# A change to a kernel

A Trainium2 kernel in raw Bass. Each change is traced through the code before it is run; then its result is given, and at the end why.

## The inputs

From the reference program:

~~~python
kernel_name = 'mk_seq_preln_d1_jaxref_r4_237fb2'
~~~

The reference program's inputs, by name, type and shape:

~~~text
L0_attn_x: float32 [4, 1024, 256]
L0_attn_wq: float32 [256, 1024]
L0_attn_wk_down: float32 [256, 64]
L0_attn_wv_down: float32 [256, 64]
L0_attn_wk_up: float32 [32, 128]
L0_attn_wv_up: float32 [32, 128]
L0_attn_wo: float32 [1024, 256]
L0_ffn_attn_mask: bool [1024, 1024]
L0_ffn_Wg: float32 [256, 16]
L0_ffn_Wq: float32 [16, 256, 64]
L0_ffn_bq: float32 [16, 64]
L0_ffn_Wkv: float32 [16, 256, 128]
L0_ffn_bkv: float32 [16, 128]
L0_ffn_Wo: float32 [16, 64, 256]
L0_ffn_bo: float32 [256]
L0_ffn_ln_g: float32 [256]
L0_ffn_ln_b: float32 [256]
~~~

## The kernel

This version passes the check below. Parts that the changes do not touch are left out, as marked.

~~~python
from contextlib import ExitStack
import concourse.bass as bass
from concourse import mybir
B, T, D = 4, 1024, 256
NH, NKV, DH, DL = 8, 2, 128, 32
HG = NH // NKV
P = 128
TT = T // P
CH = 512
NC = T // CH
CT = CH // P
ND = D // P
KS = 3 * DL
KM = KS + 2
EPS = 1e-5
SCALE = DH ** -0.5
MASKED = -(2.0 ** 126)
TILES = [(c, kt) for c in range(NC) for kt in range(CT * (c + 1))]
NE = len(TILES)
def first_query(c, kt):
    return max(0, kt - CT * c) * P
def st_units():
    out = []
    for e, (c, kt) in enumerate(TILES):
        per = max(1, CH // (CH - first_query(c, kt)))
        per = 4 if per >= 4 else per
        out += [(e, h, per) for h in range(0, HG, per)]
    return out
ST = st_units()
NST = len(ST)
ST_END = [1 + max(n for n, u in enumerate(ST) if u[0] == e) for e in range(NE)]
def mx_units():
    out = []
    for t in range(TT):
        w = (t % CT + 1) * P
        per = HG if HG * w <= 2 * CH else 2
        out += [(t, h, per, 1, w) for h in range(0, HG, per)]
        if t >= CT:
            out += [(t, h, 2, 0, CH) for h in range(0, HG, 2)]
    return out
MX = mx_units()
NMX = len(MX)
MX_C0 = sum(u[0] < CT for u in MX)
MX_AT = [1, 1, 2, 1, 2, 2, 2, 2, 2, 2, 1, 2]
MX_AT_FIRST = [4, 4, 2, 3, 2, 3, 3, 3, 2, 2, 1, 1]
MX_EARLY = 4
def mx_beside(kind, g, e):
    if kind == LAST and g == 1:
        return []
    if kind == FIRST and g == 0:
        todo = [(0, n) for n in range(MX_C0 + MX_EARLY, NMX)] + [(1, n) for n in range(NMX)]
        at = MX_AT_FIRST
    else:
        todo, at = [(1, n) for n in range(NMX)], MX_AT
    return todo[sum(at[:e]):sum(at[:e + 1])]
def mx_share(left, part):
    return (len(left) if part == 3 else 1) if left and part != 1 else 0
FIRST, MID, LAST = 0, 1, 2
assert sum(MX_AT_FIRST) == 2 * NMX - MX_C0 - MX_EARLY
assert sum(MX_AT) == NMX and NMX % 2 == 0 and NST % 2 == 0 and NE == 12
USES_START = ["xT0", "xT1", "k0", "wq0", "qa0", "xT2", "xT3", "k1", "qa1", "wq1", "qb0", "v", "m0", "qb1", "wo"]
WINDOW0 = [["", "xT0"], ["m1", "sum1"], ["sT1", "xT1"], ["rT1", ""], ["f2", "xT2"], ["f3", "m0"],
# ... lines 63 to 65 left out
WINDOW0_FIRST = [["", ""], ["", "xT0"], ["", "xT1"], ["m1", "xT2"], ["", "xT3"], ["sum0", ""],
                 ["sT0", "m0"], ["rT0", "k0"], ["", "qa0"], ["", "k1"], ["", "qa1"], ["", ""]]
def without(window, *names):
    return [["" if u in names else u for u in uses] for uses in window]
USES_AT = {
    FIRST: [WINDOW0_FIRST, WINDOW1],
    MID: [WINDOW0, WINDOW1],
    LAST: [without(WINDOW0, "xT0", "xT1", "xT2", "xT3", "k0", "k1", "qa0", "qa1"),
           without(WINDOW1, "qb0", "qb1", "v", "m0")],
}
USES_END = ["sum1", "sT1", "rT1", "f2", "f3"]
NORM1_AT = [(e, part) for e in range(4) for part in (0, 2)]
POOL_AT = {1: [("clear", 1), ("clear", 2), ("add", 1, 0, 2)],
           3: [("clear", 3), ("add", 1, 2, HG), ("add", 3, 0, HG)],
           5: [("add", 5, 0, HG)],
           7: [("clear", 8), ("add", 7, 0, 2)],
           9: [("clear", 9), ("add", 7, 2, HG)],
           11: [("clear", 10), ("clear", 11), ("add", 9, 0, HG), ("clear", NE), ("add", 11, 0, HG)]}
HALF_AT = (2, 3)
BIAS_AT = 1
SCALE_AT, ADD_AT = (4, 0), (5, 0)
RSQRT1_AT, RSQRT0_AT = 6, 9
NORMAL_AT = 4
def program(nc, x_d, wq_d, wkd_d, wvd_d, up_d, wo_d, lng_d, lnb_d, out_d):
    F, R = mybir.dt.float32, mybir.dt.float32r
    ACT, ALU, AX = mybir.ActivationFunctionType, mybir.AluOpType, mybir.AxisListType
    with ExitStack() as ctx:
        def sb(name, shape, dtype=F):
            return ctx.enter_context(nc.sbuf_tensor(name, shape, dtype))
        def ps(name, shape, dtype=F):
            return ctx.enter_context(nc.psum_tensor(name, shape, dtype))
        def sem(name):
            return ctx.enter_context(nc.semaphore(name))
        ident = sb("ident", [P, P])
        ident_r = sb("ident_r", [P, P], R)
        mask_r = sb("mask_r", [P, HG, P], R)
        ones = sb("ones", [P, DL])
        minus_half = sb("minus_half", [P, TT])
        lng = sb("lng", [P, D])
        lnb = sb("lnb", [P, D])
        wqk = sb("wqk", [P, ND, NH * DL])
        wkd = sb("wkd", [P, ND, NKV * DL])
        wvd = sb("wvd", [P, ND, NKV * DL])
        wvo = sb("wvo", [P, NKV, D])
        upT = sb("upT", [P, 2, DL])
        x = sb("x", [P, B, TT, D])
        xn = sb("xn", [P, TT, D])
        xnT = sb("xnT", [P, ND, T])
        q_hi = sb("q_hi", [P, T], R)
        q_lo = sb("q_lo", [P, T], R)
        k_hi = sb("k_hi", [NKV * DL, T], R)
        k_lo = sb("k_lo", [NKV * DL, T], R)
        v_both = sb("v_both", [P, TT, NKV * DL])
        qs = [sb(f"qs{g}", [KM, NC, HG, CH], R) for g in range(NKV)]
        ks = [sb(f"ks{g}", [KM, T], R) for g in range(NKV)]
        v = [sb(f"v{g}", [P, TT, DL]) for g in range(NKV)]
        pr = sb("pr", [P, 8, HG, CH])
        u_raw = sb("u_raw", [P, CH])
        s_raw = sb("s_raw", [P, CH])
# ... lines 125 to 130 left out
        mx_lo = sb("mx_lo", [HG * CT, P], R)
        st1 = sb("st1", [P, B, TT, 6])
        mv1 = sb("mv1", [P, B, TT, 2])
        var1 = sb("var1", [P, TT])
        neg = sb("neg", [P, TT])
        neg2 = sb("neg2", [P, CT])
        rstd1 = sb("rstd1", [P, B, TT])
        shift1 = sb("shift1", [P, B, TT])
        st2 = sb("st2", [P, CT, 6])
        mv2 = sb("mv2", [P, CT, 2])
        var2 = sb("var2", [P, CT])
        rstd2 = sb("rstd2", [P, CT])
        shift2 = sb("shift2", [P, CT])
        x1b = sb("x1b", [P, CT, D])
        y = sb("y", [P, CT, D])
        mask = y[:, 0, 0:P]
        wo_in = pr[:, 1, :, :].rearrange("p a b -> p (a b)").rearrange("p (h n) -> p h n", h=NH)
        wqT = pr[:, 2, :, :].rearrange("p a b -> p (a b)").rearrange("p (h n) -> p h n", h=NH)
        mx_ps = [ps(f"mx_ps{i}", [P, 2 * CH]) for i in range(2)]
        st_ps = [ps(f"st_ps{i}", [P, CH]) for i in range(2)]
        u_ps = ps("u_ps", [P, CH])
        sh_ps = ps("sh_ps", [P, CH])
        start_ps = [sh_ps, st_ps[0], st_ps[1], u_ps]
        weights_in = sem("weights_in")
        wq_in = sem("wq_in")
        wo_loaded = sem("wo_loaded")
        ln_in = sem("ln_in")
        x0_in = [sem(f"x0_in{i}") for i in range(2 * NC)]
        x_in = [sem(f"x_in{b}") for b in range(1, B)]
        const_step = sem("const_step")
        consts_ready = sem("consts_ready")
        sh_full = sem("sh_full")
        sh_read = sem("sh_read")
        start_read = [sem(f"start_read{i}") for i in range(4)]
        hi_ready = sem("hi_ready")
        mx_full = sem("mx_full")
        mx_free = sem("mx_free")
        mx_hi_ready = sem("mx_hi_ready")
        max_ready = sem("max_ready")
        rows_in = sem("rows_in")
        st_full = sem("st_full")
        exp_done = sem("exp_done")
        diag_done = sem("diag_done")
        pair_done = sem("pair_done")
        pv_done = sem("pv_done")
        u_read = sem("u_read")
        wide_ready = sem("wide_ready")
        u_ready = sem("u_ready")
        v_ready = sem("v_ready")
        qstack_in = [[sem(f"qstack_in{g}{c}") for c in range(NC)] for g in range(NKV)]
        kstack_in = [[sem(f"kstack_in{g}{c}") for c in range(NC)] for g in range(NKV)]
        stats_step = sem("stats_step")
        stats_ready = sem("stats_ready")
        pool_step = sem("pool_step")
        rstd1_ready = sem("rstd1_ready")
# ... lines 186 to 198 left out
        def flat(table):
            return [name for e in range(NE) for name in table[e] if name]
        def wait_apart(eng, *waits):
            for s, v in waits:
                eng.wait_ge(s, v)
                eng.sem_inc(carrier, 1)
        PV_AHEAD, PAIRS_AHEAD, U_AHEAD = 3, 2, 1
        def pv_count(w, tiles):
            return w * NE + (PV_AHEAD + tiles)
        def pair_count(w, pairs):
            return w * (NE // 2) + (PAIRS_AHEAD + pairs)
        def u_count(w, chunks):
            return w * NC + (U_AHEAD + chunks)
        def y_count(b, chunks):
            return b * NC + chunks
        def uses_of(kind):
            return sum(len(flat(USES_AT[kind][g])) for g in range(NKV))
        def uses_before(b):
            if isinstance(b, int) and b == 0:
                return 0
            return (b - 1) * uses_of(MID) + uses_of(FIRST)
        def start_bank(name):
            return start_ps[USES_START.index(name) % len(start_ps)]
        def start_sem(name):
            return start_read[USES_START.index(name) % len(start_ps)]
        def start_full(name):
            return USES_START.index(name) + 1
        def wait_start(eng, name):
            eng.wait_ge(start_sem(name), USES_START.index(name) // len(start_ps) + 1)
        def sh_fills(n):
            return n + (len(USES_START) + 1)
        def use_no(b, g, kind, name):
            before = len(flat(USES_AT[kind][0])) if g else 0
            return uses_before(b) + (before + flat(USES_AT[kind][g]).index(name))
        USES_ALL = uses_before(B - 1) + uses_of(LAST)
        def m0_use(w):
            b, g = divmod(w - 1, NKV)
            return use_no(b, g, FIRST if b == 0 else LAST if b == B - 1 else MID, "m0")
        def sum0_before(b, g, kind):
            if g:
                return use_no(b, 0, kind, "sum0")
            names = flat(USES_AT[MID][1])
            return uses_before(b) - (len(names) - names.index("sum0"))
        def row_of(w, c, part):
            return (qs[w % NKV][KS + part:KS + part + 1, c, :, :].rearrange("p h q -> p (h q)")
                    .rearrange("p (r q) -> p r q", q=P).bitcast(F))
        block = ctx.enter_context(nc.Block())
        @block.sync
        def _(sp):
# ... lines 248 to 251 left out
            def load_x(b):
                sp.dma_start(x[:, b, :, :], x_d[b].rearrange("(t p) d -> p t d", p=P)).then_inc(x_in[b - 1], 16)
# ... lines 254 to 266 left out
            def stack_lo(*pieces):
                for kind, g, c in pieces:
                    s = slice(c * CH, (c + 1) * CH)
                    if kind == "k":
                        sp.dma_start(ks[g][DL:2 * DL, s].bitcast(F), k_lo[g * DL:(g + 1) * DL, s].bitcast(F)
                                     ).then_inc(kstack_in[g][c], 16)
                    else:
                        sp.dma_start(qs[g][2 * DL:3 * DL, c, :, :].bitcast(F), q_lo[:, s].bitcast(F)
                                     ).then_inc(qstack_in[g][c], 16)
# ... lines 276 to 291 left out
            stack_lo(("k", 1, 1), ("q", 1, 1))
            sp.dma_start(lng[:, :], lng_d[None, :].to_broadcast([P, D])).then_inc(ln_in, 16)
            sp.dma_start(lnb[:, :], lnb_d[None, :].to_broadcast([P, D])).then_inc(ln_in, 16)
            for b in range(2, B):
                load_x(b)
            def batch(b, kind):
                w = b * 2
                put_rows(w, 1, use_no(b, 0, kind, "m1"))
                put_rows(w + 1, 0, use_no(b, 0, kind, "m0"))
                if kind != FIRST:
                    put(b - 1, 0)
                if kind == LAST:
                    put_rows(w + 1, 1, use_no(b, 1, kind, "m1"))
                    put(b - 1, 1)
                    return
                sp.wait_ge(st_full, w * NST + ST_END[7])
                stack_hi(b + 1, ("k", 0, 0), ("q", 0, 0))
                sp.wait_ge(sh_read, use_no(b, 0, kind, "k0") + 1)
                stack_lo(("k", 0, 0))
                sp.wait_ge(sh_read, use_no(b, 0, kind, "qa0") + 1)
                stack_lo(("q", 0, 0))
                sp.wait_ge(st_full, w * NST + NST)
                stack_hi(b + 1, ("k", 0, 1), ("q", 0, 1))
                sp.wait_ge(sh_read, use_no(b, 0, kind, "k1") + 1)
                stack_lo(("k", 0, 1))
                sp.wait_ge(sh_read, use_no(b, 0, kind, "qa1") + 1)
                stack_lo(("q", 0, 1))
                put_rows(w + 1, 1, use_no(b, 1, kind, "m1"))
                put_rows(w + 2, 0, use_no(b, 1, kind, "m0"))
                if kind != FIRST:
                    put(b - 1, 1)
                sp.wait_ge(st_full, w * NST + (NST + ST_END[7]))
                stack_hi(b + 1, ("q", 1, 0), ("k", 1, 0))
                sp.wait_ge(sh_read, use_no(b, 1, kind, "qb0") + 1)
                stack_lo(("q", 1, 0), ("k", 1, 0))
                sp.wait_ge(st_full, w * NST + 2 * NST)
                stack_hi(b + 1, ("q", 1, 1), ("k", 1, 1))
                sp.wait_ge(sh_read, use_no(b, 1, kind, "qb1") + 1)
                stack_lo(("q", 1, 1), ("k", 1, 1))
            def put_rows(w, c, n):
                sp.wait_ge(mx_hi_ready, w * NC + c + 1)
                sp.dma_start(row_of(w, c, 0), mx_hi[:, :].bitcast(F)).then_inc(rows_in, 16)
                sp.wait_ge(sh_read, n + 1)
                sp.dma_start(row_of(w, c, 1), mx_lo[:, :].bitcast(F)).then_inc(rows_in, 16)
            def put(b, c):
                sp.wait_ge(y_ready, y_count(b, c + 1))
                sp.dma_start(out_d.rearrange("b (c t p) d -> b c p t d", c=NC, p=P)[b, c], y[:, :, :]
                             ).then_inc(out_done, 16)
            batch(0, FIRST)
            for b in range(1, B - 1):
                batch(b, MID)
            batch(B - 1, LAST)
            put(B - 1, 0)
            put(B - 1, 1)
            sp.wait_ge(out_done, 16 * y_count(B, 0))
        @block.tensor
        def _(pe):
            def shared(n):
                if isinstance(n, int) and n == 0:
                    wait_start(pe, USES_START[(len(USES_START) - 1) // 4 * 4])
                else:
                    pe.wait_ge(sh_read, n)
            def starting(name):
                i = USES_START.index(name)
                if i >= len(start_ps):
                    wait_start(pe, USES_START[i - len(start_ps)])
            def st(w, g, n):
                e, h0, nh = ST[n]
                c, kt = TILES[e]
                off = first_query(c, kt)
                width = CH - off
                if n == 0 or ST[n - 1][0] != e:
                    if kt == 0:
                        pe.wait_ge(rows_in, w * 64 + 32 * (c + 1))
                if not (isinstance(w, int) and w == 0 and n < 2):
                    pe.wait_ge(exp_done, w * NST + (n - 1))
                nc.tensor.matmul(st_ps[n % 2][:, 0:nh * width], ks[g][0:KM, kt * P:(kt + 1) * P],
                                 qs[g][0:KM, c, h0:h0 + nh, off:CH], start=True, stop=True).then_inc(st_full, 1)
            def mx(w, bb, g, n):
                t, h0, nh, own, width = MX[n]
                if n == 0:
                    pe.wait_ge(qstack_in[g][0], (bb + 1) * 16 * 3)
                    pe.wait_ge(kstack_in[g][0], (bb + 1) * 16 * 3)
                if n == MX_C0:
                    pe.wait_ge(qstack_in[g][1], (bb + 1) * 16 * 3)
                    pe.wait_ge(kstack_in[g][1], (bb + 1) * 16 * 3)
                if not (isinstance(w, int) and w == 0 and n < 2):
                    pe.wait_ge(mx_free, w * NMX + (n - 1))
                pitch = 2 * CH // nh if width * nh > CH else width
                k0 = (t // CT) * CH if own else 0
                bank = mx_ps[n % 2]
                together = max(1, CH // pitch) if own else 1
                for i0 in range(0, nh, together):
                    heads = range(i0, i0 + together)
                    for i in heads:
                        last = nc.tensor.matmul(bank[:, i * pitch:i * pitch + width],
                                                qs[g][0:KS, t // CT, h0 + i, t % CT * P:(t % CT + 1) * P],
                                                ks[g][0:KS, k0:k0 + width], start=i == i0, stop=not own)
                    if own:
                        diagonals = bank[:, i0 * pitch:(i0 + together) * pitch].rearrange(
                            "p (h k) -> p h k", h=together)[:, :, width - P:width]
                        last = nc.tensor.matmul(diagonals, ident_r[:, :], mask_r[:, 0:together, :], start=False, stop=True)
                last.then_inc(mx_full, 1)
            def pv(w, g, e):
                c, kt = TILES[e]
                off = first_query(c, kt)
                slot = e // 2 if e % 2 == 0 else 6 + (e // 2) % 2
                if e == 0:
                    pe.wait_ge(v_ready, w + 1)
                if kt == 0 and not (isinstance(w, int) and w == 0 and c == 0):
                    pe.wait_ge(u_read, u_count(w, c))
                if kt >= CT * c:
                    pe.wait_ge(diag_done, w * TT + (kt + 1))
                else:
                    pe.wait_ge(exp_done, w * NST + ST_END[e])
                for h in range(HG):
                    last = nc.tensor.matmul(u_ps[h * DL:(h + 1) * DL, off:CH], v[g][:, kt, :],
                                            pr[:, slot, h, off:CH], start=kt == 0, stop=kt == CT * (c + 1) - 1)
                last.then_inc(pv_done, 1)
            def sums(w, c):
                pairs = [e for e in range(0, NE, 2) if TILES[e][0] == c]
                for e in pairs:
                    off = first_query(*TILES[e])
                    pe.wait_ge(pair_done, pair_count(w, e // 2 + 1))
                    for h in range(HG):
                        last = nc.tensor.matmul(sh_ps[h * DL:(h + 1) * DL, off:CH], ones[:, :],
                                                pr[:, e // 2, h, off:CH], start=e == pairs[0], stop=e == pairs[-1])
                return last
            def fill(name, n, w, wn, nb):
                bank = sh_ps
                if n is None:
                    starting(name)
                    bank = start_bank(name)
                else:
                    shared(n)
                c = int(name[-1]) if name[-1].isdigit() else 0
                kind = name.rstrip("0123456789")
                if kind == "xT":
                    pe.wait_ge(xn_ready, nb * TT + (2 * c + 2))
                    for i in range(2):
                        for d in range(ND):
                            j = 2 * i + d
                            last = nc.tensor.transpose(bank[:, j * P:(j + 1) * P],
                                                       xn[:, 2 * c + i, d * P:(d + 1) * P], ident[:, :])
                elif kind == "k":
                    if n is None:
                        pe.wait_ge(weights_in, 3 * 16)
                        wait_start(pe, f"xT{2 * c}")
                        wait_start(pe, f"xT{2 * c + 1}")
                    for d in range(ND):
                        last = nc.tensor.matmul(bank[0:NKV * DL, :], wkd[:, d, :],
                                                xnT[:, d, c * CH:(c + 1) * CH], start=d == 0, stop=d == ND - 1)
                elif kind in ("qa", "qb"):
                    if n is None:
                        wait_start(pe, "wq0" if kind == "qa" else "wq1")
                    for d in range(ND):
                        gq = 0 if kind == "qa" else 1
                        last = nc.tensor.matmul(bank[:, :], wqk[:, d, gq * P:(gq + 1) * P],
                                                xnT[:, d, c * CH:(c + 1) * CH], start=d == 0, stop=d == ND - 1)
                elif kind == "v":
                    for t in range(TT):
                        for d in range(ND):
                            last = nc.tensor.matmul(bank[:, t * NKV * DL:(t + 1) * NKV * DL],
                                                    xnT[:, d, t * P:(t + 1) * P], wvd[:, d, :],
                                                    start=d == 0, stop=d == ND - 1)
                elif kind == "m":
                    if c == 0:
                        pe.wait_ge(mx_free, wn * NMX + MX_C0)
                        m = mx_part[:, 0, 1, :, :]
                    else:
                        pe.wait_ge(max_ready, w + 1)
                        m = mx_all[:, :, :]
                    last = nc.tensor.transpose(bank[0:HG * CT, 0:P], m.rearrange("p h t -> p (h t)"), ident[:, :])
                elif kind == "sum":
                    last = sums(w - c, c)
                elif kind == "sT":
                    for t in range(CT):
                        last = nc.tensor.transpose(bank[:, t * P:(t + 1) * P], s_raw[:, t * P:(t + 1) * P],
                                                   ident[:, :])
                elif kind == "rT":
# ... lines 472 to 487 left out
            def fold(name):
                starting(name)
                if name == "wq0":
                    pe.wait_ge(wq_in, 16)
                g = int(name[-1])
                for d in range(ND):
                    for h in range(HG):
                        last = nc.tensor.matmul(start_bank(name)[:, (d * HG + h) * DL:(d * HG + h + 1) * DL],
                                                wqT[:, g * HG + h, d * P:(d + 1) * P], upT[:, 0, :], start=True, stop=True)
                last.then_inc(sh_full, 1)
# ... lines 498 to 522 left out
            def batch(b, kind):
                for g in range(NKV):
                    w = b * 2 + g
                    wn = b * 2 + (g + 1)
                    no_m = kind == LAST and g == 1
                    for e in range(NE):
                        units = list(range(ST_END[e - 1], ST_END[e])) if e else []
                        after = []
                        if e == NE - 1 and not no_m:
                            after = list(range(ST_END[0]))
                        beside = mx_beside(kind, g, e)
                        names = USES_AT[kind][g][e]
                        for part in range(4):
                            if units:
                                st(w, g, units.pop(0))
                            elif after and part >= 2:
                                st(wn, 1 - g, after.pop(0))
                            if part == 1 and names[0]:
                                fill(names[0], use_no(b, g, kind, names[0]), w, wn, b + 1)
                            if part == 1 and e and e % 2 == 0:
                                pv(w, g, e - 2)
                                pv(w, g, e - 1)
                            for _ in range(mx_share(beside, part)):
                                ahead, n = beside.pop(0)
                                if ahead:
                                    mx(wn, b + g, 1 - g, n)
                                else:
                                    mx(w, b, g, n)
                            if part == 3 and names[1]:
                                fill(names[1], use_no(b, g, kind, names[1]), w, wn, b + 1)
                    if after:
                        st(wn, 1 - g, after.pop(0))
                    pv(w, g, NE - 2)
                    pv(w, g, NE - 1)
                    for n in after:
                        st(wn, 1 - g, n)
# ... lines 559 to 565 left out
        def _(act):
            def exps(w, e, sum_before, between=None):
# ... lines 568 to 579 left out
                for n in range(n0, ST_END[e]):
                    _, h0, nh = ST[n]
                    if n == n0 + 2 and between:
                        between()
                    act.wait_ge(st_full, w * NST + (n + 1))
                    nc.scalar.activation(pr[:, slot, h0:h0 + nh, off:CH],
                                         st_ps[n % 2][:, 0:nh * width].rearrange("p (h q) -> p h q", h=nh),
                                         ACT.Exp, scale=SCALE).then_inc(exp_done, 1)
            def copy_u(w, c):
                act.wait_ge(pv_done, pv_count(w, CT if c == 0 else NE))
                if not (isinstance(w, int) and w == 0 and c == 0):
                    act.wait_ge(u_ready, u_count(w, c))
                nc.scalar.activation(u_raw[:, :], u_ps[:, :], ACT.Copy).then_inc(u_read, 1)
            def take_v():
                for g in range(NKV):
                    nc.scalar.activation(v[g][:, :, :], v_both[:, :, g * DL:(g + 1) * DL], ACT.Copy).then_inc(v_ready, 1)
            def read(name, n, w, g, nb):
# ... lines 597 to 624 left out
                elif kind == "sum":
                    nc.scalar.activation(s_raw[:, :], bank[:, :], ACT.Copy).then_inc(done, 1)
                elif kind == "v":
                    if not (isinstance(nb, int) and nb == 0):
# ... lines 629 to 631 left out
                else:
                    wm = w + 1 if c == 0 else w
                    if not (wm == 0 and c == 0):
                        act.wait_ge(rows_in, wm * 64 + 32 * c)
                    nc.scalar.activation(mx_hi[:, :], bank[0:HG * CT, 0:P], ACT.Copy, scale=-1.0).then_inc(mx_hi_ready, 1)
                    if n is None:
                        act.wait_ge(mx_hi_ready, 1)
# ... lines 639 to 641 left out
            def normal(b, t):
                if t == 0:
                    act.wait_ge(shift1_ready, NC + b)
                nc.scalar.activation(xn[:, t, :], x[:, b, t, :], ACT.Identity, bias=shift1[:, b, t:t + 1],
                                     scale=rstd1[:, b, t:t + 1]).then_inc(xn_ready, 1)
            def half(b, c, tiles):
                if tiles[0] == 0:
                    act.wait_ge(shift2_ready, b * NC + c + 1)
                    if b or c:
                        act.wait_ge(out_done, 16 * (b * NC + c))
                for t in tiles:
                    last = nc.scalar.activation(y[:, t, :], x[:, b, c * CT + t, :], ACT.Identity, bias=shift2[:, t:t + 1],
                                                scale=rstd2[:, t:t + 1])
                if tiles[-1] == CT - 1:
                    last.then_inc(half_ready, 1)
# ... lines 657 to 660 left out
            def setup(name, dst, src):
                act.wait_ge(sh_full, start_full(name))
                nc.scalar.activation(dst, src, ACT.Copy).then_inc(start_sem(name), 1)
# ... lines 664 to 676 left out
            def batch(b, kind):
                for g in range(NKV):
                    w = b * 2 + g
                    no_before = kind == FIRST and g == 0
                    sums = [None if no_before else sum0_before(b, g, kind),
                            None if no_before else use_no(b, g, kind, "sum1")]
                    for e in range(NE):
                        names = USES_AT[kind][g][e]
                        def read_use(name):
                            if name:
                                read(name, use_no(b, g, kind, name), w, g, b + 1)
                        if e:
                            many = ST_END[e] - ST_END[e - 1] > 2
                            exps(w, e, sums[TILES[e][0]], (lambda: read_use(names[0])) if many else None)
                            if not many:
                                read_use(names[0])
                        if e == CT:
                            copy_u(w, 0)
                        read_use(names[1])
                        if g == 0 and e < 4 and kind == FIRST:
                            normal(b + 1, 2 * e)
                            normal(b + 1, 2 * e + 1)
                        if g == 1 and b + 2 < B and e >= NORMAL_AT:
                            normal(b + 2, e - NORMAL_AT)
                        if g == 1 and kind == LAST and e == NE - 1:
                            half(b, 0, range(CT))
                        if kind != FIRST and e in HALF_AT:
                            i = HALF_AT.index(e)
                            half(b - 1, g, range(2 * i, 2 * i + 2))
                    if g == 0:
                        exps(b * 2 + 1, 0, use_no(b, 0, kind, "sum0"))
                    elif kind != LAST:
                        exps(b * 2 + 2, 0, use_no(b, 1, kind, "sum0"))
                    copy_u(w, 1)
                    if g and kind != LAST:
                        act.wait_ge(sh_read, use_no(b, 1, kind, "v") + 1)
                        take_v()
# ... lines 714 to 721 left out
        def _(dve):
            def maxima(w, n):
                t, h0, nh, own, width = MX[n]
                pitch = 2 * CH // nh if width * nh > CH else width
                if n == 0 and w:
                    dve.wait_ge(sh_full, start_full("m0") if w == 1 else sh_fills(m0_use(w - 1)))
                dve.wait_ge(mx_full, w * NMX + (n + 1))
                nc.vector.tensor_reduce(mx_part[:, t // CT, own, h0:h0 + nh, t % CT],
                                        mx_ps[n % 2][:, 0:nh * pitch].rearrange("p (h k) -> p h k", h=nh)[:, :, 0:width],
                                        AX.X, ALU.max).then_inc(mx_free, 1)
            def both_max(w, uses_done):
                dve.wait_ge(mx_free, w * NMX + NMX)
                if uses_done:
                    dve.wait_ge(sh_full, uses_done)
                nc.vector.tensor_reduce(mx_all[:, :, :].rearrange("p h t -> p (h t)"),
                                        mx_part[:, 1, :, :, :].rearrange("p o h t -> p (h t) o"), AX.X, ALU.max
                                        ).then_inc(max_ready, 1)
            def low_max(w, c, n):
                bank = sh_ps if n is not None else start_bank("m0")
                done = sh_read if n is not None else start_sem("m0")
                dve.wait_ge(sh_full, start_full("m0") if n is None else sh_fills(n))
                dve.wait_ge(mx_hi_ready, w * NC + c + 1)
                nc.vector.scalar_tensor_tensor(out=mx_lo[:, :], in0=bank[0:HG * CT, 0:P], scalar=-1.0,
                                               in1=mx_hi[:, :].bitcast(F), op0=ALU.mult, op1=ALU.subtract).then_inc(done, 1)
            def norm1_stats(b, tiles, count):
                for t in tiles:
                    last = nc.vector.bn_stats(st1[:, b, t, :], x[:, b, t, :])
                last.then_inc(stats_step, 1)
                dve.wait_ge(stats_step, count)
                for t in tiles:
                    last = nc.vector.bn_aggr(mv1[:, b, t, :], st1[:, b, t, :])
                last.then_inc(stats_ready, 1)
            def stats_of(b):
                dve.wait_ge(x_in[b - 1], 16)
                norm1_stats(b, range(TT), 2 * NC + b)
            def norm1_apply(bb, t):
                if bb and t == 0:
                    dve.wait_ge(rstd1_ready, NC + bb)
                nc.vector.tensor_scalar(xn[:, t, :], x[:, bb, t, :], mv1[:, bb, t, 0:1],
                                        rstd1[:, bb, t:t + 1], ALU.subtract, ALU.mult).then_inc(xn_ready, 1)
            def reciprocals(n):
                dve.wait_ge(sh_full, sh_fills(n))
                nc.vector.reciprocal(r_q[:, :, :], sh_ps[:, :].rearrange("p (t h l) -> p t h l", t=CT, h=HG)[:, :, :, 0]
                                     ).then_inc(sh_read, 1)
            def divide(w, g, c, n):
                dve.wait_ge(sh_full, sh_fills(n))
                dve.wait_ge(u_read, u_count(w, c + 1))
                nc.vector.tensor_tensor(uT[g][:, c * CH:(c + 1) * CH], sh_ps[:, :], u_raw[:, :], ALU.mult
                                        ).then_inc(sh_read, 1)
                dve.wait_ge(sh_read, n + 1)
                dve.sem_inc(u_ready, 1)
            def residual(b, j, n):
                dve.wait_ge(sh_full, sh_fills(n))
                two = x[:, b, 2 * j:2 * j + 2, :]
                nc.vector.tensor_tensor(two, sh_ps[:, :].rearrange("p (i d) -> p i d", i=2), two, ALU.add
                                        ).then_inc(sh_read, 1)
                wait_apart(dve, (sh_read, n + 1))
                for t in range(2 * j, 2 * j + 2):
                    last = nc.vector.bn_stats(st2[:, t % CT, :], x[:, b, t, :])
                if j % 2:
                    last.then_inc(ln_step, 1)
            def norm2_stats(steps):
                wait_apart(dve, (ln_step, steps + 1))
                for t in range(CT):
                    last = nc.vector.bn_aggr(mv2[:, t, :], st2[:, t, :])
                last.then_inc(var_ready, 1)
            def scale_half(b, c):
                dve.wait_ge(half_ready, b * NC + c + 1)
                nc.vector.tensor_tensor(y[:, :, :], y[:, :, :], lng[:, None, :].to_broadcast([P, CT, D]), ALU.mult
                                        ).then_inc(y_step, 1)
            def add_half(b, c):
                dve.wait_ge(x1b_ready, b * NC + c + 1)
                dve.wait_ge(y_step, b * NC + c + 1)
                nc.vector.tensor_tensor(y[:, :, :], y[:, :, :], x1b[:, :, :], ALU.add).then_inc(y_ready, 1)
            def finish(b, c):
                scale_half(b, c)
                add_half(b, c)
# ... lines 799 to 855 left out
            def batch(b, kind):
                steps = 0 if kind == FIRST else b * 2 - 1
                for g in range(NKV):
                    w = b * 2 + g
                    wn = b * 2 + (g + 1)
                    no_m = kind == LAST and g == 1
                    for e in range(NE):
                        units = mx_beside(kind, g, e)
                        here = list(units)
                        names = USES_AT[kind][g][e]
                        for part in range(4):
                            if part == 1 and names[0]:
                                use(names[0], b, g, kind)
                            for _ in range(mx_share(units, part)):
                                ahead, n = units.pop(0)
                                maxima(wn if ahead else w, n)
                            if part == 3 and names[1]:
                                use(names[1], b, g, kind)
                            if kind != FIRST and (e, part) == SCALE_AT:
                                scale_half(b - 1, g)
                            if kind != FIRST and (e, part) == ADD_AT:
                                add_half(b - 1, g)
                        if (0, NMX - 1) in here:
                            both_max(w, 0)
                        if (1, NMX - 1) in here:
                            both_max(wn, sh_fills(use_no(b, g, kind, "m1")))
                        if ("f3" if g == 0 else "f1") in USES_AT[kind][g][e]:
                            norm2_stats(steps)
                            steps += 1
                        if g == 1 and e == 1 and b + 2 < B:
                            stats_of(b + 2)
                return steps
            batch(0, FIRST)
            for b in range(1, B - 1):
                batch(b, MID)
            steps = batch(B - 1, LAST)
            reciprocals(USES_ALL + 1)
            divide(2 * B - 1, 1, 1, USES_ALL + 2)
            finish(B - 1, 0)
            residual(B - 1, 2, USES_ALL + 3)
            residual(B - 1, 3, USES_ALL + 4)
            norm2_stats(steps)
            finish(B - 1, 1)
        @block.gpsimd
        def _(pool):
            pool.sem_inc(pair_done, PAIRS_AHEAD)
            nc.gpsimd.memset(ident[:, :], 0.0).then_inc(const_step, 1)
            nc.gpsimd.memset(mask[:, :], 0.0).then_inc(const_step, 1)
            pool.wait_ge(const_step, 2)
            nc.gpsimd.affine_select(out=ident[:, :], in_=ident[:, :], compare_op=ALU.not_equal, fill=1.0, base=0,
                                    pattern=[[-1, P]], channel_multiplier=1).then_inc(const_step, 1)
            nc.gpsimd.affine_select(out=mask[:, :], in_=mask[:, :], compare_op=ALU.is_ge, fill=MASKED, base=0,
                                    pattern=[[-1, P]], channel_multiplier=1).then_inc(const_step, 1)
            pool.wait_ge(const_step, 4)
            nc.gpsimd.tensor_copy(ident_r[:, :], ident[:, :])
            nc.gpsimd.tensor_copy(mask_r[:, :, :], mask[:, None, :].to_broadcast([P, HG, P])).then_inc(consts_ready, 1)
            def rsqrt1(b, t0, t1, count, step, step1):
                pool.wait_ge(stats_ready, count)
                if step1 > 1:
                    pool.wait_ge(shift1_ready, step1 - 1)
                nc.gpsimd.tensor_scalar(neg[:, t0:t1], mv1[:, b, t0:t1, 0], -1.0, None, ALU.mult)
                nc.gpsimd.tensor_scalar(var1[:, t0:t1], mv1[:, b, t0:t1, 1], EPS, None, ALU.add).then_inc(pool_step, 1)
                pool.wait_ge(pool_step, step)
                nc.gpsimd.tensor_tensor(rstd1[:, b, t0:t1], var1[:, t0:t1], minus_half[:, t0:t1], ALU.pow
                                        ).then_inc(rstd1_ready, 1)
                pool.wait_ge(rstd1_ready, step1)
                nc.gpsimd.tensor_tensor(shift1[:, b, t0:t1], neg[:, t0:t1], rstd1[:, b, t0:t1], ALU.mult
                                        ).then_inc(shift1_ready, 1)
            def rsqrt2(count, step):
                pool.wait_ge(var_ready, count)
                if count > 1:
                    pool.wait_ge(shift2_ready, count - 1)
                    pool.wait_ge(half_ready, count - 1)
                nc.gpsimd.tensor_scalar(neg2[:, :], mv2[:, :, 0], -1.0, None, ALU.mult)
                nc.gpsimd.tensor_scalar(var2[:, :], mv2[:, :, 1], 1.0 + EPS, EPS * EPS, ALU.mult, ALU.add).then_inc(pool_step, 1)
                pool.wait_ge(pool_step, step)
                nc.gpsimd.tensor_tensor(rstd2[:, :], var2[:, :], minus_half[:, 0:CT], ALU.pow).then_inc(rstd_ready, 1)
                pool.wait_ge(rstd_ready, count)
                nc.gpsimd.tensor_tensor(shift2[:, :], neg2[:, :], rstd2[:, :], ALU.mult).then_inc(shift2_ready, 1)
            def diagonal(w, e):
                c, kt = TILES[e]
                off = first_query(c, kt)
                slot = e // 2 if e % 2 == 0 else 6 + (e // 2) % 2
                wait_apart(pool, (exp_done, w * NST + ST_END[e]))
                blk = pr[:, slot, :, off:off + P]
                nc.gpsimd.affine_select(out=blk, in_=blk, compare_op=ALU.is_ge, fill=0.0, base=0,
                                        pattern=[[0, HG], [1, P]], channel_multiplier=-1).then_inc(diag_done, 1)
            def pair(w, e, h0, h1):
                c, kt = TILES[e]
                off = first_query(c, kt)
                pool.wait_ge(pv_done, pv_count(w, e))
                if kt >= CT * c:
                    pool.wait_ge(diag_done, w * TT + (kt + 1))
                else:
                    pool.wait_ge(exp_done, w * NST + ST_END[e])
                even = pr[:, e // 2, h0:h1, off:CH]
                last = nc.gpsimd.tensor_tensor(even, even, pr[:, 6 + (e // 2) % 2, h0:h1, off:CH], ALU.add)
                if h1 == HG:
                    last.then_inc(pair_done, 1)
            def add_bias(b, c, reads):
                pool.wait_ge(sh_read, reads)
                if b or c:
                    pool.wait_ge(y_ready, b * NC + c)
                nc.gpsimd.tensor_tensor(x1b[:, :, :], x[:, b, c * CT:(c + 1) * CT, :],
                                        lnb[:, None, :].to_broadcast([P, CT, D]), ALU.add).then_inc(x1b_ready, 1)
            pool.wait_ge(consts_ready, 2)
            for c in range(NC):
                rsqrt1(0, c * CT, (c + 1) * CT, 2 * c + 2, c + 1, c + 1)
            rsqrt1(1, 0, TT, 2 * NC + 1, NC + 1, NC + 1)
            pool.wait_ge(ln_in, 2 * 16)
            diagonal(0, 0)
            def batch(b, kind):
                powers = 0 if kind == FIRST else b * 2 - 1
                pows = NC + 1 + sum((i > 0) + (i + 2 < B) + 1 for i in range(b))
                for g in range(NKV):
                    w = b * 2 + g
                    for e in range(1, NE):
                        if e == BIAS_AT and kind != FIRST:
                            f_read = use_no(b, 0, kind, "f3") if g else use_no(b - 1, 1, FIRST if b == 1 else MID, "f1")
                            add_bias(b - 1, g, f_read + 1)
                        for what, tile, *heads in POOL_AT.get(e, []):
                            if what == "add":
                                pair(w, tile, *heads)
                            elif tile < NE:
                                diagonal(w, tile)
                            elif not (kind == LAST and g == 1):
                                diagonal(b * 2 + (g + 1), 0)
                        if e == 3 and g == 1 and b + 2 < B:
                            pows += 1
                            rsqrt1(b + 2, 0, TT, 2 * NC + b + 2, pows, NC + b + 2)
                        if g == 0 and e == RSQRT1_AT and kind != FIRST:
                            pows += 1
                            powers += 1
                            rsqrt2(powers, pows)
                        if g == 1 and e == (RSQRT0_AT if kind == LAST else NE - 1):
                            pows += 1
                            powers += 1
                            rsqrt2(powers, pows)
                            if kind == LAST:
                                add_bias(b, 0, use_no(b, g, kind, "f1") + 1)
                return powers, pows
            batch(0, FIRST)
            for b in range(1, B - 1):
                batch(b, MID)
            powers, pows = batch(B - 1, LAST)
            rsqrt2(powers + 1, pows + 1)
            add_bias(B - 1, 1, USES_ALL + len(USES_END))
def kernel(L0_attn_x, L0_attn_wq, L0_attn_wk_down, L0_attn_wv_down, L0_attn_wk_up, L0_attn_wv_up, L0_attn_wo,
# ... lines 1004 to 1006 left out
    from concourse.bass_utils import run_bass_kernel_spmd
    nc = bacc.Bacc("TRN2", target_bir_lowering=False, num_devices=1)
    by_head = np.asarray(L0_attn_wq).reshape(D, NH, DH).transpose(2, 1, 0)
    up = np.stack([np.asarray(L0_attn_wk_up).T, np.asarray(L0_attn_wv_up).T], axis=1)
# ... lines 1011 to 1013 left out
    for name, a in given.items():
        a = np.ascontiguousarray(a)
        arrays[f"in_{name}"] = a
        args.append(nc.dram_tensor(f"in_{name}", a.shape, mybir.dt.from_np(a.dtype), kind="ExternalInput").ap())
    out = nc.dram_tensor("out_y", (B, T, D), mybir.dt.float32, kind="ExternalOutput").ap()
# ... lines 1019 to 1022 left out
~~~

## The check

Each version is built for the chip and then run in the instruction-level simulator with its race detector on. The run must end, and the outputs must be finite and agree with the reference within bounds. A version can fail by a data race, a semaphore race, a deadlock, NaN or inf, wrong values, a read of memory that it has not written, or a refusal by the build. The simulator fills memory that was never written with NaN and refuses most reads of bytes that still belong to an earlier tile.

## Change 1, to the kernel above

~~~diff
--- before.py
+++ after.py
@@ -75,12 +75,7 @@
 }
 USES_END = ["sum1", "sT1", "rT1", "f2", "f3"]
 NORM1_AT = [(e, part) for e in range(4) for part in (0, 2)]
-POOL_AT = {1: [("clear", 1), ("clear", 2), ("add", 1, 0, 2)],
-           3: [("clear", 3), ("add", 1, 2, HG), ("add", 3, 0, HG)],
-           5: [("add", 5, 0, HG)],
-           7: [("clear", 8), ("add", 7, 0, 2)],
-           9: [("clear", 9), ("add", 7, 2, HG)],
-           11: [("clear", 10), ("clear", 11), ("add", 9, 0, HG), ("clear", NE), ("add", 11, 0, HG)]}
+POOL_AT = {1: [(1, 0, HG)], 3: [(3, 0, HG)], 5: [(5, 0, HG)], 7: [(7, 0, HG)], 9: [(9, 0, HG)], 11: [(11, 0, HG)]}
 HALF_AT = (2, 3)
 BIAS_AT = 1
 SCALE_AT, ADD_AT = (4, 0), (5, 0)
@@ -99,6 +94,7 @@
         ident = sb("ident", [P, P])
         ident_r = sb("ident_r", [P, P], R)
         mask_r = sb("mask_r", [P, HG, P], R)
+        mask_t = sb("mask_t", [P, P], R)
         ones = sb("ones", [P, DL])
         minus_half = sb("minus_half", [P, TT])
         lng = sb("lng", [P, D])
@@ -144,6 +140,7 @@
         x1b = sb("x1b", [P, CT, D])
         y = sb("y", [P, CT, D])
         mask = y[:, 0, 0:P]
+        mask_turned = y[:, 1, 0:P]
         wo_in = pr[:, 1, :, :].rearrange("p a b -> p (a b)").rearrange("p (h n) -> p h n", h=NH)
         wqT = pr[:, 2, :, :].rearrange("p a b -> p (a b)").rearrange("p (h n) -> p h n", h=NH)
         mx_ps = [ps(f"mx_ps{i}", [P, 2 * CH]) for i in range(2)]
@@ -170,7 +167,6 @@
         rows_in = sem("rows_in")
         st_full = sem("st_full")
         exp_done = sem("exp_done")
-        diag_done = sem("diag_done")
         pair_done = sem("pair_done")
         pv_done = sem("pv_done")
         u_read = sem("u_read")
@@ -365,8 +361,14 @@
                         pe.wait_ge(rows_in, w * 64 + 32 * (c + 1))
                 if not (isinstance(w, int) and w == 0 and n < 2):
                     pe.wait_ge(exp_done, w * NST + (n - 1))
-                nc.tensor.matmul(st_ps[n % 2][:, 0:nh * width], ks[g][0:KM, kt * P:(kt + 1) * P],
-                                 qs[g][0:KM, c, h0:h0 + nh, off:CH], start=True, stop=True).then_inc(st_full, 1)
+                diagonal = kt >= CT * c
+                bank = st_ps[n % 2][:, 0:nh * width]
+                last = nc.tensor.matmul(bank, ks[g][0:KM, kt * P:(kt + 1) * P], qs[g][0:KM, c, h0:h0 + nh, off:CH],
+                                        start=True, stop=not diagonal)
+                if diagonal:
+                    last = nc.tensor.matmul(bank.rearrange("p (h q) -> p h q", h=nh)[:, :, 0:P], ident_r[:, :],
+                                            mask_t[:, None, :].to_broadcast([P, nh, P]), start=False, stop=True)
+                last.then_inc(st_full, 1)
             def mx(w, bb, g, n):
                 t, h0, nh, own, width = MX[n]
                 if n == 0:
@@ -400,10 +402,7 @@
                     pe.wait_ge(v_ready, w + 1)
                 if kt == 0 and not (isinstance(w, int) and w == 0 and c == 0):
                     pe.wait_ge(u_read, u_count(w, c))
-                if kt >= CT * c:
-                    pe.wait_ge(diag_done, w * TT + (kt + 1))
-                else:
-                    pe.wait_ge(exp_done, w * NST + ST_END[e])
+                pe.wait_ge(exp_done, w * NST + ST_END[e])
                 for h in range(HG):
                     last = nc.tensor.matmul(u_ps[h * DL:(h + 1) * DL, off:CH], v[g][:, kt, :],
                                             pr[:, slot, h, off:CH], start=kt == 0, stop=kt == CT * (c + 1) - 1)
@@ -901,13 +900,17 @@
             pool.sem_inc(pair_done, PAIRS_AHEAD)
             nc.gpsimd.memset(ident[:, :], 0.0).then_inc(const_step, 1)
             nc.gpsimd.memset(mask[:, :], 0.0).then_inc(const_step, 1)
-            pool.wait_ge(const_step, 2)
+            nc.gpsimd.memset(mask_turned[:, :], 0.0).then_inc(const_step, 1)
+            pool.wait_ge(const_step, 3)
             nc.gpsimd.affine_select(out=ident[:, :], in_=ident[:, :], compare_op=ALU.not_equal, fill=1.0, base=0,
                                     pattern=[[-1, P]], channel_multiplier=1).then_inc(const_step, 1)
             nc.gpsimd.affine_select(out=mask[:, :], in_=mask[:, :], compare_op=ALU.is_ge, fill=MASKED, base=0,
                                     pattern=[[-1, P]], channel_multiplier=1).then_inc(const_step, 1)
-            pool.wait_ge(const_step, 4)
+            nc.gpsimd.affine_select(out=mask_turned[:, :], in_=mask_turned[:, :], compare_op=ALU.is_ge, fill=MASKED, base=0,
+                                    pattern=[[1, P]], channel_multiplier=-1).then_inc(const_step, 1)
+            pool.wait_ge(const_step, 6)
             nc.gpsimd.tensor_copy(ident_r[:, :], ident[:, :])
+            nc.gpsimd.tensor_copy(mask_t[:, :], mask_turned[:, :])
             nc.gpsimd.tensor_copy(mask_r[:, :, :], mask[:, None, :].to_broadcast([P, HG, P])).then_inc(consts_ready, 1)
             def rsqrt1(b, t0, t1, count, step, step1):
                 pool.wait_ge(stats_ready, count)
@@ -932,22 +935,11 @@
                 nc.gpsimd.tensor_tensor(rstd2[:, :], var2[:, :], minus_half[:, 0:CT], ALU.pow).then_inc(rstd_ready, 1)
                 pool.wait_ge(rstd_ready, count)
                 nc.gpsimd.tensor_tensor(shift2[:, :], neg2[:, :], rstd2[:, :], ALU.mult).then_inc(shift2_ready, 1)
-            def diagonal(w, e):
-                c, kt = TILES[e]
-                off = first_query(c, kt)
-                slot = e // 2 if e % 2 == 0 else 6 + (e // 2) % 2
-                wait_apart(pool, (exp_done, w * NST + ST_END[e]))
-                blk = pr[:, slot, :, off:off + P]
-                nc.gpsimd.affine_select(out=blk, in_=blk, compare_op=ALU.is_ge, fill=0.0, base=0,
-                                        pattern=[[0, HG], [1, P]], channel_multiplier=-1).then_inc(diag_done, 1)
             def pair(w, e, h0, h1):
                 c, kt = TILES[e]
                 off = first_query(c, kt)
+                pool.wait_ge(exp_done, w * NST + ST_END[e])
                 pool.wait_ge(pv_done, pv_count(w, e))
-                if kt >= CT * c:
-                    pool.wait_ge(diag_done, w * TT + (kt + 1))
-                else:
-                    pool.wait_ge(exp_done, w * NST + ST_END[e])
                 even = pr[:, e // 2, h0:h1, off:CH]
                 last = nc.gpsimd.tensor_tensor(even, even, pr[:, 6 + (e // 2) % 2, h0:h1, off:CH], ALU.add)
                 if h1 == HG:
@@ -963,7 +955,6 @@
                 rsqrt1(0, c * CT, (c + 1) * CT, 2 * c + 2, c + 1, c + 1)
             rsqrt1(1, 0, TT, 2 * NC + 1, NC + 1, NC + 1)
             pool.wait_ge(ln_in, 2 * 16)
-            diagonal(0, 0)
             def batch(b, kind):
                 powers = 0 if kind == FIRST else b * 2 - 1
                 pows = NC + 1 + sum((i > 0) + (i + 2 < B) + 1 for i in range(b))
@@ -973,13 +964,8 @@
                         if e == BIAS_AT and kind != FIRST:
                             f_read = use_no(b, 0, kind, "f3") if g else use_no(b - 1, 1, FIRST if b == 1 else MID, "f1")
                             add_bias(b - 1, g, f_read + 1)
-                        for what, tile, *heads in POOL_AT.get(e, []):
-                            if what == "add":
-                                pair(w, tile, *heads)
-                            elif tile < NE:
-                                diagonal(w, tile)
-                            elif not (kind == LAST and g == 1):
-                                diagonal(b * 2 + (g + 1), 0)
+                        for tile, h0, h1 in POOL_AT.get(e, []):
+                            pair(w, tile, h0, h1)
                         if e == 3 and g == 1 and b + 2 < B:
                             pows += 1
                             rsqrt1(b + 2, 0, TT, 2 * NC + b + 2, pows, NC + b + 2)
~~~

### Trace

1. Hunks in order.
 - `POOL_AT` becomes one full-height add per odd tile, with no clears.
 - `mask_t` is new, [P, P] in float32r, 512 bytes a partition.
 - `mask_turned` is an alias of `y[:, 1, 0:P]`.
 - Semaphore `diag_done` goes.
 - `st` adds a second matmul into `st_ps` on diagonal tiles.
 - `pv` no longer waits on `diag_done`, but on `exp_done` for every tile.
 - The constants gain a memset, an affine_select and a copy; `const_step` counts become 3 and 6.
 - Pool's `diagonal` goes, with its calls, and `pair` waits on `exp_done` and then `pv_done`.

2. Is the mask the right way round? Score tiles hold keys on partitions (`ks` is stationary) and queries on the free axis. `pattern=[[1, P]], channel_multiplier=-1` gives q - p, keeps 0 where q >= p, and fills MASKED where the key exceeds the query. The removed affine_select used the same `[1, P]` term and the same multiplier. The product is `ident_r`.T @ `mask_t`, which is `mask_t`. Orientation is correct.

3. Are the masked columns right? For e=0, c=0, kt=0: off=0, width=512, nh=1, so columns 0:128 are masked. For e=2, kt=2: off=256, width=256, nh=2, and the view (h q) takes columns 0:128 of each 256. For e=11, kt=7, c=1: off=384, width=128, nh=4, all 512 columns. A middle tile, e=5 with kt=1 and c=1, has 1 >= 4 false and gets one matmul with `stop=True`. Queries off to off+128 are the block that meets keys kt*128 onward, so the diagonal block always sits at the start of the width.

4. Does the accumulation work? The first matmul has `start=True` and covers nh*width columns, at most 512 fp32, which is one bank. The Trainium skill's PSUM page says such a matmul clears the bank's bits and sets them on the columns it writes, and a matmul without the flag then adds. The second writes a subset of those columns. No other group is open in `st_ps[n % 2]`: the next fill waits for `exp_done`. TensorE matmuls complete in program order, so the increment on the second covers both.

5. Can the sum turn into NaN or inf? The identity multiplies by 0 or 1, and MASKED is -2^126, a finite power of two. Score plus -2^126 is finite. Times `SCALE` it is about -7.5e36, whose exponential is 0. Unmasked entries have 0 added. The row maximum comes from the separately masked `mx`, so unmasked exponents stay unchanged. Previously excluded exponentials are no longer even formed at their true value.

6. Is the operand legal? `mask_t[:, None, :].to_broadcast([P, nh, P])` is a moving operand with a zero step in a free dimension: partitions come from dim 0, at most 512 columns, float32r on both sides. The skill's SBUF page requires dim 0 to step one row and leaves later dims as element steps. The output view is strided, as `diagonals` already is in `mx`, with contiguous runs of 128. Both operands are written as R by Pool copies.

7. Who writes `mask_t` before PE reads it? Memsets bring `const_step` to 3, the selects to 6, and the copy follows the wait. `mask_t` is copied before `mask_r`, whose completion raises `consts_ready`. Each Q7 core runs its instructions in turn, and the later instruction completes only when all eight cores have finished, so its increment covers the earlier copy. The PE's own constants wait is in left-out lines. The printed `mx` already needs `mask_r`, completed later than `mask_t`, and the max rows from it precede the first `st` through `rows_in`. Any wait on `const_step` in a left-out line cannot be judged.

8. Does the alias clash? `mask_turned` covers bytes of `y` distinct from `mask`. The printed writer of `y` is `half`, which first waits for `shift2_ready`; Pool raises that well after the constant copies. This closes for the printed code.

9. `pv` without `diag_done`: it waits for w*12-tile exponentials through `w * NST + ST_END[e]`. ACT alone raises `exp_done`, in order. With w=0, e=0 this is ST_END[0]=1, tile 0's single unit. The masked zeros are already in `pr`, so no later Pool write to the odd slot or the even block is needed.

10. `pair`: for e=1 it reads slot 6 and updates slot 0. `exp_done` to ST_END[1] covers tiles 0 and 1. `pv_count(w, 1)` is w*12+4: with three counts ahead, pv(0) has finished reading slot 0 before it is overwritten. pv(1) and the pair both only read slot 6. At e=11, pv(10) has finished. `sums` still waits for `pair_done`, raised once per odd tile since h1 is always HG; six per window, as `pair_count` expects. Splitting the add earlier made no extra count.

11. Slot reuse by ACT: the waits in `exps` are left out in part. The counters they could use, `pv_done`, `pair_done` and `sh_full`, keep their meaning and totals. Removing a Pool writer removes its own hazards on `pr`.

12. Could the moved adds deadlock? At e=9 `pair(9)` now precedes `rsqrt2` in LAST, g=1. It needs pv(8), issued by PE at e=10 part 1. Does ACT need that rsqrt before producing what PE needs? `half(b, 0)` comes at e=11, after `exps(w, 11)`, so neither exp 9 nor pv(8) depends on it. `add_bias` after it feeds DVE's `finish`, which is after the batch. `pair(1)` at e=1 needs pv(0) at PE e=2, as its first half already did; `rsqrt1` at e=3 and `rsqrt2` at e=6 have the same or fewer predecessors otherwise. `pair(7)` at 7 needs pv(6) at e=8. No cycle appears.

13. Space: printed tensors are large. The printed ones before the gap come to 190,880 bytes with `s_raw`; `x1b` and `y` add 8,192, `mx_lo` 512, the statistics about 1,536, `mask_t` 512, giving 201,632. The gap holds `uT` (8,192 if [P, T] each) and some small tensors, against about 212,992. Some 3 KiB would remain for the rest; a 2,048-byte wide reciprocal, `mx_hi` and the maxima would still leave a little over 100 bytes. The total cannot be formed exactly, so space remains the main uncertainty.

14. Weighing: masking, accumulation, ordering and the schedule all close on printed lines. The riskiest new access is the second matmul into `st_ps`, closed by `start=False` over columns just written and by `last.then_inc(st_full, 1)`. The tight SBUF total is a residual risk of a build refusal. The forecast is that the version passes.

Verdict before the run: it passes the check (chance of passing: 82 in 100).

### Result

The version passed the check. It also gave the right result on a Trainium2 chip.

## Why change 1 passed

A near version failed with a data race:

~~~text
RaceCondition: Single-core race (core 0)
READ(pr) without proper synchronization with prior op WRITE(pr) which is Activation instruction #474, but this READ is only synchronized with Activation instructions through #473.
Prior Instruction I-4298 : ACT Activation wait:S[st_full]>=304 out=[dt.float32@pr_set+14720:[[16384, 128], [512, 4], [1, 128]]] in=[dt.float32@st_ps1_set:[[512, 128], [1, 512]], 0, 0.08838834764831845, 0] func=ActivationFunctionType.Exp  update:S[exp_done]++1
[cut]
~~~

From that version to this one:

~~~diff
--- before.py
+++ after.py
@@ -939,4 +939,5 @@
                 c, kt = TILES[e]
                 off = first_query(c, kt)
+                pool.wait_ge(exp_done, w * NST + ST_END[e])
                 pool.wait_ge(pv_done, pv_count(w, e))
                 even = pr[:, e // 2, h0:h1, off:CH]
~~~

`pair(w, e, ...)` reads odd tile e, and for a diagonal tile such as 11 the removed `diag_done` wait had also ordered it after that tile's exponentials. `pv_count(w, e)` covers only pv tiles 0 to e-1, so the line that keeps the read right is `pool.wait_ge(exp_done, w * NST + ST_END[e])`.

The near version lacks only that line. Its message gives pr offset 14720 = 7*2048 + 384: slot 7, off 384. With NST = 38, `st_full`>=304 is 8*38, so w=7 and e=11, which fixes the pair as `pair(7, 11)`. The pv(10) wait brings in exponentials only through tile 10, hence one instruction short.

Other pairs get the order indirectly. Before pv(e-1), PE has issued the second following `st`, whose `exp_done` wait covers tile e. For e=11 in earlier windows the `after` units do this. In LAST with g=1, `no_m` leaves `after` empty.

The rule, from the code and the message, is that a Pool read of `pr` needs a wait reaching its ACT writer. The masking sum holds by `start=False` onto columns just written, as the PSUM page describes.

The trace in hindsight. The forecast was right. Step 10 decided it: `exp_done` covers the odd tile, and pv(10) has finished reading before tile 11's add. It did not single out the last window, where the wait is indispensable.

Step 8, "The printed writer of `y` is `half`": `scale_half` and `add_half` write `y` too; they follow `half` through `half_ready` and `y_step`. Step 9, "w*12-tile exponentials": the count is `w * NST`, 38 units a window, plus `ST_END[e]`. The same step's "ST_END[0]=1, tile 0's single unit" is false too: tile 0 has width 512 and one head a unit, so it has four units and `ST_END[0]` is 4; the wait written in the code still covers the whole tile.

The byte sums of step 13 recount correctly to 201,632. Its remainder was a guess at left-out tensors, and the build settles that space suffices. Steps 7 and 11 rested partly on left-out waits; the passing run supports them in the simulator only, while the chip run separately gave the right result.

To carry over. When a change removes a semaphore that also carried a producer's completion, check that each remaining consumer still waits for that producer, directly or indirectly. Trace the last window too, where later work that ordered it indirectly is absent.
